# A change to a kernel

A Trainium2 kernel in Tile for eight cores. Each change is traced through the code before it is run; then its result is given, and at the end why.

## The reference

~~~python
import numpy as np
import jax
import jax.numpy as jnp
def _softmax(x, axis=-1):
    return jax.nn.softmax(x, axis=axis)
def _gelu(x):
    return jax.nn.gelu(x, approximate=True)
def _silu(x):
    return jax.nn.silu(x)
def _sigmoid(x):
    return jax.nn.sigmoid(x)
def _layernorm(x, axis=-1, eps=1e-05):
    m = jnp.mean(x, axis=axis, keepdims=True)
    v = jnp.var(x, axis=axis, keepdims=True)
    return (x - m) / jnp.sqrt(v + eps)
def _scatter_add(tgt, idx, src, axis=0):
    return tgt.at[idx].add(src)
def _segment_sum(src, seg, n):
    return jax.ops.segment_sum(src, seg, n)
kernel_name = 'mk_seq_preln_d1_jaxref_r8_77fbf1'
def setup_float32(seed: int=0):
    np.random.seed(seed)
    _w = jnp.asarray
    def _L0_attn_setup():
        import jax, jax.numpy as jnp
        import numpy as np
        N_HEADS = 16
        key = jax.random.key(0)
        ks = jax.random.split(key, 9)
        B, S, D = (2, 256, 256)
        s = 0.02
        return {'X': jax.random.normal(ks[0], (B, S, D), jnp.float32), 'Wq': jax.random.normal(ks[1], (D, D), jnp.float32) * s, 'bq': jax.random.normal(ks[2], (D,), jnp.float32) * s, 'Wk': jax.random.normal(ks[3], (D, D), jnp.float32) * s, 'bk': jax.random.normal(ks[4], (D,), jnp.float32) * s, 'Wv': jax.random.normal(ks[5], (D, D), jnp.float32) * s, 'bv': jax.random.normal(ks[6], (D,), jnp.float32) * s, 'Wo': jax.random.normal(ks[7], (D, D), jnp.float32) * s, 'bo': jax.random.normal(ks[8], (D,), jnp.float32) * s}
    _L0_attn_in = _L0_attn_setup()
    def _L0_ffn_setup():
        import jax, jax.numpy as jnp
        import numpy as np
        K_TOP = 2
        key = jax.random.key(0)
        k0, k1, k2 = jax.random.split(key, 3)
        B, S, D, E, F = (4, 256, 256, 8, 256)
        x = jax.random.normal(k0, (B, S, D), dtype=jnp.float32)
        Wr = jax.random.normal(k1, (D, E), dtype=jnp.float32) * 0.02
        We = jax.random.normal(k2, (E, D, F), dtype=jnp.float32) * 0.02
        be = jnp.zeros((E, F), dtype=jnp.float32)
        return {'x': x, 'Wr': Wr, 'We': We, 'be': be}
    _L0_ffn_in = _L0_ffn_setup()
    _d = {'L0_attn_X': _L0_attn_in['X'], 'L0_attn_Wq': _L0_attn_in['Wq'], 'L0_attn_bq': _L0_attn_in['bq'], 'L0_attn_Wk': _L0_attn_in['Wk'], 'L0_attn_bk': _L0_attn_in['bk'], 'L0_attn_Wv': _L0_attn_in['Wv'], 'L0_attn_bv': _L0_attn_in['bv'], 'L0_attn_Wo': _L0_attn_in['Wo'], 'L0_attn_bo': _L0_attn_in['bo'], 'L0_ffn_Wr': _L0_ffn_in['Wr'], 'L0_ffn_We': _L0_ffn_in['We'], 'L0_ffn_be': _L0_ffn_in['be']}
    _x0 = _d['L0_attn_X']
    _d['L0_attn_X'] = jax.random.normal(jax.random.fold_in(jax.random.key(0), 1), (1, 2048, 256), dtype=_x0.dtype)
    del _x0
    return _d
def reference_float32(L0_attn_X, L0_attn_Wq, L0_attn_bq, L0_attn_Wk, L0_attn_bk, L0_attn_Wv, L0_attn_bv, L0_attn_Wo, L0_attn_bo, L0_ffn_Wr, L0_ffn_We, L0_ffn_be):
    def _L0_attn_ref(X, Wq, bq, Wk, bk, Wv, bv, Wo, bo):
        import jax, jax.numpy as jnp
        import numpy as np
        N_HEADS = 16
        B, S, D = X.shape
        H = N_HEADS
        d_head = D // H
        scale = jnp.asarray(1.0 / np.sqrt(np.sqrt(d_head)), X.dtype)
        Q = (X @ Wq.T + bq).reshape(B, S, H, d_head) * scale
        K = (X @ Wk.T + bk).reshape(B, S, H, d_head) * scale
        V = (X @ Wv.T + bv).reshape(B, S, H, d_head)
        scores = jnp.einsum('bqhd,bkhd->bhqk', Q, K)
        causal = jnp.tril(jnp.ones((S, S), bool))
        scores = jnp.where(causal[None, None], scores, -jnp.inf)
        attn = jax.nn.softmax(scores.astype(jnp.float32), axis=-1).astype(X.dtype)
        out = jnp.einsum('bhqk,bkhd->bqhd', attn, V).reshape(B, S, D)
        return out @ Wo.T + bo
    def _L0_ffn_ref(x, Wr, We, be):
        import jax, jax.numpy as jnp
        import numpy as np
        K_TOP = 2
        logits = jnp.einsum('bsd,de->bse', x, Wr)
        w, sel = jax.lax.top_k(logits, K_TOP)
        w = jax.nn.softmax(w, axis=-1)
        E = We.shape[0]
        gate = jnp.einsum('bsk,bske->bse', w, jax.nn.one_hot(sel, E, dtype=w.dtype))
        out = jnp.zeros(x.shape[:2] + (We.shape[2],), dtype=x.dtype)
        for e in range(E):
            out = out + gate[..., e:e + 1] * (jnp.einsum('bsd,df->bsf', x, We[e]) + be[e])
        return out
    x = L0_attn_X
    x = x + _L0_attn_ref(_layernorm(x, axis=-1), L0_attn_Wq, L0_attn_bq, L0_attn_Wk, L0_attn_bk, L0_attn_Wv, L0_attn_bv, L0_attn_Wo, L0_attn_bo)
    x = x + _L0_ffn_ref(_layernorm(x, axis=-1), L0_ffn_Wr, L0_ffn_We, L0_ffn_be)
    return x
_drawn_inputs = setup_float32
def setup_float32(seed=0):
    import zlib
    import numpy as np
    out = dict(_drawn_inputs(seed))
    spreads = {'L0_ffn_be': (0.0, 0.1)}
    factors = {'L0_attn_Wq': 8.0,
     'L0_attn_bq': 8.0,
     'L0_attn_Wk': 8.0,
     'L0_attn_bk': 8.0,
     'L0_attn_Wv': 4.347,
     'L0_attn_bv': 2.722}
    for name, (base, spread) in spreads.items():
        noise = np.random.default_rng([zlib.crc32(name.encode()), seed]).standard_normal(out[name].shape)
        drawn = base * np.exp(spread * noise) if base else spread * noise
        out[name] = jnp.asarray(drawn.astype(out[name].dtype))
    for name, factor in factors.items():
        out[name] = (out[name] * factor).astype(out[name].dtype)
    return out
def setup_inputs():
    return {k: jnp.asarray(v).astype(jnp.bfloat16) for k, v in setup_float32(0).items()}
def reference(**inputs):
    out = reference_float32(**{k: v.astype(jnp.float32) for k, v in inputs.items()})
    return jax.tree.map(lambda v: v.astype(jnp.bfloat16), out)
~~~

## The kernel

This version passes the check below. Parts that the changes do not touch are left out, as marked.

~~~python
import math
from concourse import bass, mybir
from concourse.libnrt import CoreAddress, get_dma_mask_from_physical, logical_to_physical_core_id
F32 = mybir.dt.float32
BF16 = mybir.dt.bfloat16
F16 = mybir.dt.float16
I32 = mybir.dt.int32
ACT = mybir.ActivationFunctionType
ALU = mybir.AluOpType
S, D, H, DH, E = 2048, 256, 16, 16, 8
P = 128
EPS = 1e-5
NEG = -1.0e9
SHIFT = 45.0
DEN_LO, DEN_HI = 1.2e-32, 1.0e33
SAFE = P
def input_shard_spec():
    return {}
def kernel(tc, ins, outs):
    nc = tc.nc
    X = ins["L0_attn_X"][0]
    out = outs[0]
# ... lines 23 to 25 left out
    with (
        tc.sbuf_pool(name="const", bufs=1) as cp,
        tc.sbuf_pool(name="work", bufs=2) as wp,
        tc.psum_pool(name="sc", bufs=2) as scp,
        tc.psum_pool(name="oa", bufs=1) as oap,
        tc.psum_pool(name="wk", bufs=2) as wkp,
    ):
        with tc.manual_schedule():
            body(tc, nc, X, out, (Wq, Wk, Wv, Wo), (bq, bv, bo), (Wr, We, be), cp, wp, scp, oap, wkp)
def body(tc, nc, X, out, attn_w, attn_b, ffn, cp, wp, scp, oap, wkp):
    Wq, Wk, Wv, Wo = attn_w
    bq, bv, bo = attn_b
    Wr, We, be = ffn
    V, A, G, T, SP = nc.vector, nc.scalar, nc.gpsimd, nc.tensor, nc.sync
    A.preload_act_table_set("natural_log_exp_and_others")
    xq = [cp.tile([P, D], BF16, name=f"xq{t}") for t in range(2)]
    xk = [cp.tile([P, 4, D], BF16, name="xk0")]
    xs = {n: cp.tile([P, D], BF16, name="xs" + n) for n in ("near", "far")}
    w_sb = {n: cp.tile([P, 2, D], BF16, name=f"w{n}") for n in "qkvo"}
    bqc = cp.tile([P, 2], BF16, name="bqc")
    bvb = cp.tile([P, D], BF16, name="bvb")
    boT = cp.tile([P, 2], BF16, name="boT")
    bo_z = cp.tile([P, D], BF16, name="bo_z")
    wr_sb = cp.tile([P, 2, E], BF16, name="wr_sb")
    we_sb = cp.tile([P, 2, E, D], BF16, name="we_sb")
    be_sb = cp.tile([2 * E, D], BF16, name="be_sb")
    sel = cp.tile([2 * E, E, P], F16, name="sel")
# ... lines 53 to 55 left out
    def wsrc(w):
        return w.rearrange("(a p) d -> p a d", p=P)
# ... lines 58 to 63 left out
    SP.dma_start(out=bqc[:], in_=bq.rearrange("(a p) -> p a", p=P))
    SP.dma_start(out=xs["near"][:], in_=X[bass.ds(pid * 64 + S // 4, P), :])
    SP.dma_start(out=w_sb["v"][:], in_=wsrc(Wv))
    SP.dma_start(out=xq[1][:], in_=Xq[bass.ds(pid, 1)][0, 1])
    SP.dma_start(out=bvb[:], in_=bv.partition_broadcast(P))
    SP.dma_start(out=xs["far"][:], in_=X[bass.ds(pid * P + S // 2, P), :])
    SP.dma_start(out=w_sb["o"][:], in_=wsrc(Wo))
    SP.dma_start(out=boT[:], in_=bo.rearrange("(a p) -> p a", p=P))
# ... lines 72 to 75 left out
    warm = cp.tile([P, 512], BF16, name="warm")
    G.memset(warm[:], 0.0)
    identf = cp.tile([P, P], F16, name="identf")
    identb = cp.tile([P, P], BF16, name="identb")
# ... lines 80 to 83 left out
    epst = cp.tile([P, 1], F32, name="epst")
    mhalf = cp.tile([P, 1], F32, name="mhalf")
    half = cp.tile([P, 1], F32, name="half")
    for tile, value in ((epst, EPS), (mhalf, -0.5), (half, 0.5)):
        G.memset(tile[:], value)
    hsel = cp.tile([P, 4, 1], F32, name="hsel")
# ... lines 90 to 96 left out
    bqf = cp.tile([P, 2], F32, name="bqf")
    W0 = P + 8
    mt = cp.tile([P, W0], F32, name="mt")
    kind = cp.tile([P, P], BF16, name="kind")
    qind = cp.tile([P, 4, 16], BF16, name="qind")
# ... lines 102 to 112 left out
    vp = [cp.tile([P, 4, H, 32], BF16, name="vp0")]
    kT_own = {n: cp.tile([P, 2, P], F16, name="kT_own_" + n) for n in xs}
    vp_own = {n: cp.tile([P, H, 32], BF16, name="vp_own_" + n) for n in xs}
    kT_all = {n: cp.tile([P, 8, 2 * P], F16, name="kT_all_" + n) for n in xs}
    vp_all = {n: cp.tile([P, 8, H * 32], BF16, name="vp_all_" + n) for n in xs}
    kT_of = {n: t[:].rearrange("p j (c k) -> p j c k", c=2) for n, t in kT_all.items()}
    vp_of = {n: t[:].rearrange("p j (h d) -> p j h d", d=32) for n, t in vp_all.items()}
    for views in (kT_of, vp_of):
        views["near"] = views["near"].rearrange("p (j two) a b -> p j two a b", two=2)[:, :, 0]
    mine = [cp.tile([P, D], BF16, name=f"mine{t}") for t in range(2)]
    every = [cp.tile([P, 7, D], BF16, name=f"every{t}") for t in range(2)]
    V.memset(vp[0][:, :, :, 16:32], 1.0)
    row0 = cp.tile([P, P], BF16, name="row0")
    ones = cp.tile([P, 1], F16, name="ones")
    G.memset(ones[:], 1.0)
    ok = [cp.tile([P, 4, 4, 1], F16, name=f"ok{t}") for t in range(2)]
    flag = [cp.tile([1, 1], I32, name=f"flag{t}") for t in range(2)]
    wT = {n: cp.tile([P, 2, D], BF16, name=f"wT{n}") for n in "qkvo"}
    def transpose_w(n, eng, early=False):
        if early:
            ps = scp.tile([P, 2, 2, D], BF16, name="sc")[:, 0]
        else:
            ps = wkp.tile([P, 2, D], BF16, name="wk")[:]
        for a in range(2):
            for b in range(2):
                T.transpose(ps[:, b, a * P:(a + 1) * P], w_sb[n][:, a, b * P:(b + 1) * P], identb[:])
        evac(eng, wT[n][:], ps)
    def evac(eng, dst, src):
        if eng is A:
            A.copy(out=dst, in_=src)
        else:
            V.tensor_copy(out=dst, in_=src)
    def stats(*pairs):
        sts = [wp.tile([P, 6], F32, name="st1", bufs=8) for _ in pairs]
        for st, (_, src) in zip(sts, pairs):
            V.bn_stats(out=st[:], in_=src)
        for st, (dst, _) in zip(sts, pairs):
            V.bn_aggr(out=dst, in_=st[:])
    class Norm:
        def __init__(self, n, name):
            self.mv = cp.tile([P, n, 2], F32, name="mv" + name)
            self.r = cp.tile([P, n], F32, name="r" + name)
            self.nm = cp.tile([P, n], F32, name="n" + name)
        def rstd_part(self, lo, hi):
            r = self.r[:, lo:hi]
            G.tensor_scalar(out=r, in0=self.mv[:, lo:hi, 1], scalar1=EPS, scalar2=None, op0=ALU.add)
            G.tensor_tensor(out=r, in0=r, in1=mhalf[:].to_broadcast([P, hi - lo]), op=ALU.pow)
        def nmr(self):
            G.tensor_tensor(out=self.nm[:], in0=self.mv[:, :, 0], in1=self.r[:], op=ALU.mult)
            G.tensor_scalar(out=self.nm[:], in0=self.nm[:], scalar1=-1.0, scalar2=None, op0=ALU.mult)
        def rstd(self, eng=G):
            if eng is G:
                self.rstd_part(0, self.mv.shape[1])
            else:
                A.activation(self.r[:], self.mv[:, :, 1], ACT.Ln, bias=epst[:, 0:1])
                A.activation(self.r[:], self.r[:], ACT.Exp, scale=-0.5)
        def apply(self, eng, i, dst, src):
            if eng is G:
                G.tensor_scalar(out=dst, in0=src, scalar1=self.r[:, i:i + 1], scalar2=self.nm[:, i:i + 1],
                                op0=ALU.mult, op1=ALU.add)
            else:
                eng.tensor_scalar(out=dst, in0=src, scalar1=self.mv[:, i, 0:1], scalar2=self.r[:, i:i + 1],
                                  op0=ALU.subtract, op1=ALU.mult)
# ... lines 176 to 180 left out
    xqh = [cp.tile([P, D], F16, name=f"xqh{t}") for t in range(2)]
    xqT = [cp.tile([P, 2, P], F16, name=f"xqT{t}") for t in range(2)]
    qz = [[cp.tile([P, 4, P], F16, name=f"qz{t}{ch}") for ch in range(2)] for t in range(2)]
    def q_T(t):
        ps = wkp.tile([P, 2, P], F16, name="wk")
        for b in range(2):
            T.transpose(ps[:, b, :], xqh[t][:, b * P:(b + 1) * P], identf[:])
        V.tensor_copy(out=xqT[t][:], in_=ps[:])
    def q_proj(t):
        ps = wkp.tile([P, 2, 1, P], F32, name="wk")
        for ch in range(2):
            for b in range(2):
                T.matmul(ps[:, ch, 0, :], lhsT=wT["q"][:, b, ch * P:(ch + 1) * P], rhs=xqT[t][:, b, :],
                         start=(b == 0), stop=(b == 1))
        return ps
    def q_pad(t, ch, ps):
        V.scalar_tensor_tensor(
            out=qz[t][ch][:], in0=ps[:, ch].to_broadcast([P, 4, P]), scalar=bqf[:, ch:ch + 1],
            in1=hsel[:].to_broadcast([P, 4, P]), op0=ALU.add, op1=ALU.mult)
    xh = [[cp.tile([P, D], F16, name=f"xh{j}") for j in range(4 * q, 4 * q + 4)] for q in range(1)]
    xT = [cp.tile([P, 2, 4 * P], F16, name=f"xT{q}") for q in range(1)]
    kT = [cp.tile([P, 2, 4 * P], F16, name=f"kT{q}") for q in range(1)]
    def key_T(q, lo, hi, eng=V):
        n = hi - lo
        ps = wkp.tile([P, 2, n * P], F16, name="wk")
        for i in range(n):
            for b in range(2):
                T.transpose(ps[:, b, i * P:(i + 1) * P], xh[q][lo + i][:, b * P:(b + 1) * P], identf[:])
        evac(eng, xT[q][:, :, lo * P:hi * P], ps[:])
    def key_k(q, ch, lo=0, hi=4, eng=V):
        chs = [ch] if ch is not None else [0, 1]
        n = hi - lo
        ps = wkp.tile([P, len(chs), n * P], F32, name="wk")
        for i, c in enumerate(chs):
            for b in range(2):
                T.matmul(ps[:, i], lhsT=wT["k"][:, b, c * P:(c + 1) * P], rhs=xT[q][:, b, lo * P:hi * P],
                         start=(b == 0), stop=(b == 1))
        evac(eng, kT[q][:, chs[0]:chs[-1] + 1, lo * P:hi * P], ps[:])
    def key_v(q, lo, hi):
        n = hi - lo
        ps = wkp.tile([P, n, H, DH], F32, name="wk")
        for i in range(n):
            for b in range(2):
                T.matmul(ps[:, i], lhsT=xT[q][:, b, (lo + i) * P:(lo + i + 1) * P], rhs=wT["v"][:, b, :],
                         start=(b == 0), stop=(b == 1))
        V.tensor_tensor(
            out=vp[q][:, lo:hi, :, 0:16], in0=ps[:],
            in1=bvb[:].rearrange("p (o h d) -> p o h d", o=1, d=DH).to_broadcast([P, n, H, DH]), op=ALU.add)
    xh_own = {n: cp.tile([P, D], F16, name="xh_own_" + n) for n in xs}
    xT_own = {n: cp.tile([P, 2, P], F16, name="xT_own_" + n) for n in xs}
    def own_stats(n):
        stats((n_own[n].mv[:, 0, :], xs[n][:]))
        n_own[n].rstd()
        G.memset(vp_own[n][:, :, 16:32], 1.0)
    def own_norm(n):
        n_own[n].apply(V, 0, xh_own[n][:], xs[n][:])
    def own_T(n):
        ps = wkp.tile([P, 2, P], F16, name="wk")
        for b in range(2):
            T.transpose(ps[:, b, :], xh_own[n][:, b * P:(b + 1) * P], identf[:])
        V.tensor_copy(out=xT_own[n][:], in_=ps[:])
    def own_k(n):
        ps = wkp.tile([P, 2, P], F32, name="wk")
        for c in range(2):
            for b in range(2):
                T.matmul(ps[:, c], lhsT=wT["k"][:, b, c * P:(c + 1) * P], rhs=xT_own[n][:, b, :],
                         start=(b == 0), stop=(b == 1))
        V.tensor_copy(out=kT_own[n][:], in_=ps[:])
    def own_v(n):
        ps = wkp.tile([P, H, DH], F32, name="wk")
        for b in range(2):
            T.matmul(ps[:], lhsT=xT_own[n][:, b, :], rhs=wT["v"][:, b, :], start=(b == 0), stop=(b == 1))
        V.tensor_tensor(out=vp_own[n][:, :, 0:16], in0=ps[:], in1=bvb[:].rearrange("p (h d) -> p h d", d=DH),
                        op=ALU.add)
    spin_ps = []
    def spin(n, width=512):
        ps = spin_ps[-1]
        for _ in range(n * 512 // width):
            T.matmul(ps[:, 0:width], lhsT=warm[:, 0:P], rhs=warm[:, 0:width], start=True, stop=True,
                     skip_group_check=True)
    def keep_warm(n, tile):
        for _ in range(n):
            T.matmul(tile[:, 2:4], lhsT=warm[:, 0:P], rhs=warm[:, 0:256].rearrange("p (a b) -> p a b", a=2),
                     start=False, stop=True, skip_group_check=True)
    spin_ps.append(oap.tile([P, 4, P], F32, name="oacc1")[:].rearrange("p a b -> p (a b)"))
    spin(5, 64)
    stats((n_first.mv[:, 1, :], xk[0][:, 0, :]))
    transpose_w("q", A, True)
    stats((n_first.mv[:, 0, :], xq[0][:]))
    n_first.rstd(A)
    transpose_w("k", A, True)
    stats((n_k1.mv[:, 0, :], xk[0][:, 1, :]))
    n_k1.rstd()
    n_k1.nmr()
    n_k1.apply(G, 0, xh[0][1][:], xk[0][:, 1, :])
    spin(2, 128)
    n_first.apply(V, 0, xqh[0][:], xq[0][:])
    n_first.apply(V, 1, xh[0][0][:], xk[0][:, 0, :])
    stats((n_k0.mv[:, 0, :], xk[0][:, 2, :]))
    q_T(0)
    key_T(0, 0, 1, A)
    stats((n_k0.mv[:, 1, :], xk[0][:, 3, :]))
    n_k0.rstd()
    spin(2, 128)
    ps_q = q_proj(0)
    q_pad(0, 0, ps_q)
# ... lines 287 to 291 left out
    SP.dma_start(out=bo_z[0:1, :], in_=bo.unsqueeze(0))
    spin(2, 128)
    cen = cp.tile([P, 2, D], BF16, name="cen")
    ov = out[0].rearrange("(t p c) d -> t p c d", t=2, c=8)
    opened = {}
    colls = {
        "keys": tc.collective(replica_groups=[list(range(8))], sems=2,
                              shared_outs=[d[n][:] for n in xs for d in (kT_all, vp_all)]),
        "rows": tc.collective(replica_groups=[list(range(8))], sems=2, shared_outs=[e[:] for e in every]),
    }
    def open_coll(name):
        opened[name] = colls[name].__enter__()
    def close_coll(name):
        colls[name].__exit__(None, None, None)
    def zero_slots(t):
        G.memset(every[t][:], 0.0)
    increments = {n: 0 for n in xs}
    def share_k(n):
        cc = opened["keys"]
        increments[n] += cc.remote_dma_broadcast_einops(
            kT_all[n][:], kT_own[n][:].rearrange("p c k -> p (c k)"), remote_sem=cc.sems[n == "far"],
            repeat="R p f -> S p R f")
    def share_v(n):
        cc = opened["keys"]
        increments[n] += cc.remote_dma_broadcast_einops(
            vp_all[n][:], vp_own[n][:].rearrange("p h d -> p (h d)"), remote_sem=cc.sems[n == "far"],
            repeat="R p f -> S p R f")
    def receive(n):
        cc = opened["keys"]
        cc.wait_inc(cc.sems[n == "far"], increments[n], acquire=[kT_all[n][:], vp_all[n][:]])
    def centering():
        G.memset(cen[:], -1.0 / D)
        for a in range(2):
            G.affine_select(out=cen[:, a], in_=cen[:, a], compare_op=ALU.not_equal, fill=1.0 - 1.0 / D, base=P * a,
                            pattern=[[-1, D]], channel_multiplier=1)
    def selectors():
        G.memset(sel[:], 0.0)
        G.affine_select(out=sel[:], in_=sel[:], compare_op=ALU.not_equal, fill=1.0, base=-E,
                        pattern=[[-1, E], [0, P]], channel_multiplier=1)
    def send(t):
        cc = opened["rows"]
        for arm in tc.SwitchCoreId([mybir.EngineType.Pool], n=128):
            rank = arm.logical % 8
            base = arm.logical - rank
            dst = logical_to_physical_core_id(base, arm.node_id_4)
            if rank:
                peer = CoreAddress.from_physical(dst)
                cc.remote_dma(
                    every[t][:, rank - 1, :], mine[t][:], remote_sem=cc.sems[t], pid=peer.pnc,
                    routing_id=peer.rid, dma_engine_mask=get_dma_mask_from_physical(arm.pa.phys, dst))
            else:
                cc.wait_entry_barrier(synchronizes=[every[t][:]])
                inc = 0
                for r in range(1, 8):
                    src = logical_to_physical_core_id(base + r, arm.node_id_4)
                    inc += get_dma_mask_from_physical(src, dst).bit_count()
                cc.wait_inc(cc.sems[t], inc, acquire=[every[t][:]])
    oacc = [oap.tile([P, 4, P], F32, name=f"oacc{t}") for t in range(2)]
    def head_of(g, m):
        return (g // 2) * 8 + 2 * m + (g % 2)
    def one(t, j):
        w = P - max(16 * j - P * t, 0)
        return [(t, j, w, (0, 1))] if w <= 64 else [(t, j, w, (0,)), (t, j, w, (1,))]
    def mix(*blocks):
        return [u for b in blocks for u in b]
    units = mix(*[one(0, j) for j in range(4)], *[one(1, j) for j in range(3)])
    units += mix(one(1, 3), *[one(0, j) for j in range(4, 8)], *[one(1, j) for j in (4, 5, 6, 7, 8, 9, 10, 11, 14, 15, 12, 13)])
    n_u = len(units)
    ptiles = {}
    def scores(u):
        t, j, w, chs = units[u]
        q, jj = divmod(j, 4)
        diag = j >= 8 * t
        ps = scp.tile([P, 2, 512], F32, name="sc")
        for ci, ch in enumerate(chs):
            for rt in range(2):
                rows = slice(64 * rt, 64 * rt + 64)
                o = ps[:, rt, ci * 4 * w:(ci + 1) * 4 * w].rearrange("p (a w) -> p a w", w=w)
                if j < 4:
                    keys = kT[0][rows, ch, jj * P:(jj + 1) * P]
                else:
                    keys = kT_of["near"][rows, j - 4, ch, :] if j < 8 else kT_of["far"][rows, j - 8, ch, :]
                T.matmul(o, lhsT=keys, rhs=qz[t][ch][rows, :, P - w:P],
                         start=(ci == 0), stop=not diag, skip_group_check=True)
                if diag:
                    T.matmul(o[:, :, 0:16], lhsT=kind[rows, :], rhs=qind[rows, :, :],
                             start=False, stop=True, skip_group_check=True)
        units_ps[u] = ps
        if u >= 2:
            exps(u)
    units_ps = {}
    def exps(u):
        t, j, w, chs = units[u]
        ps = units_ps.pop(u)
        n = len(chs)
        pt = wp.tile([P, 2, 4 * n * w], BF16, name="pt", bufs=10)
        A.activation(pt[:], ps[:, :, 0:4 * n * w], ACT.Exp, scale=0.25, bias=-SHIFT)
        ptiles[u] = pt
    started = set()
    def pv(u):
        t, j, w, chs = units[u]
        q, jj = divmod(j, 4)
        pt = ptiles.pop(u)
        if j < 4:
            vals = vp[0][:, j]
        else:
            vals = vp_of["near"][:, j - 4] if j < 8 else vp_of["far"][:, j - 8]
        for ci, ch in enumerate(chs):
            for gi in range(2):
                for m in range(4):
                    rt, a = m // 2, 2 * (m % 2) + gi
                    key = (t, m)
                    lo = ci * 4 * w + a * w
                    T.matmul(oacc[t][32 * m:32 * m + 32, 2 * ch + gi, P - w:P],
                             lhsT=vals[:, head_of(2 * ch + gi, m), :], rhs=pt[:, rt, lo:lo + w],
                             start=key not in started, stop=True, skip_group_check=True)
                    started.add(key)
    class Tail:
        def __init__(self, t, tag=""):
            self.t = t
            self.tag = tag
            mk = lambda shape, dt, name: cp.tile(shape, dt, name=f"{name}_{t}{tag}")
# ... lines 414 to 428 left out
            self.num = mk([P, E], F32, "num")
            self.ng = 2 * E if not t and not tag else E
            self.numS = mk([P, self.ng], F16, "numS")
            self.den = mk([P, 1], F32, "den")
            self.rd = mk([P, 1], F32, "rd")
            self.gT = mk([self.ng, P], F16, "gT")
        def norm(self, b0, b1, tr=None):
            t, n = self.t, b1 - b0
            given = tr is not None
            if not given:
                tr = cp.tile([P, 4, n, 32], F32, name=f"tr{t}{b0}")
            rec = cp.tile([P, 4, n, 1], F32, name=f"rec{t}{b0}{self.tag}")
            on = cp.tile([P, 2, n, 2, 16], BF16, name=f"on{t}{b0}{self.tag}")
            if given:
                pass
            elif n == 4:
                V.transpose(out=tr[:].rearrange("p g b r -> p (g b r)"),
                            in_=oacc[t][:].rearrange("p g q -> p (g q)"))
            else:
                V.transpose(out=tr[:].rearrange("p g b r -> p g (b r)"), in_=oacc[t][:, :, 32 * b0:32 * b1])
            V.reciprocal(out=rec[:], in_=tr[:, :, :, 16:17])
            self.tr[b0] = tr
            for gp in range(2):
                V.tensor_tensor(
                    out=on[:, gp].rearrange("p b g d -> p g b d"), in0=tr[:, 2 * gp:2 * gp + 2, :, 0:16],
                    in1=rec[:, 2 * gp:2 * gp + 2].to_broadcast([P, 2, n, 16]), op=ALU.mult)
            if n == 4:
                V.transpose(out=self.oT[:].rearrange("p g q -> p (g q)"),
                            in_=on[:].rearrange("p h b g d -> p (h b g d)"))
            else:
                V.transpose(out=self.oT[:, :, 32 * b0:32 * b1], in_=on[:].rearrange("p h b g d -> p h (b g d)"))
        def check(self, b0, b1):
            den = self.tr[b0][:, :, :, 16:17]
            dst = ok[self.t][:, :, b0:b1]
            V.scalar_tensor_tensor(out=dst, in0=den, scalar=DEN_HI, in1=den, op0=ALU.min, op1=ALU.is_equal)
            V.scalar_tensor_tensor(out=dst, in0=den, scalar=DEN_LO, in1=dst, op0=ALU.is_ge, op1=ALU.mult)
        def pre_outT(self, pool, name):
            self.psT_t = pool.tile([P, 4, P], F32, name=name)
            self.psT = self.psT_t[:, 0:2]
            for b in range(2):
                sl = slice(b * P, (b + 1) * P)
                T.matmul(self.psT[:, b], lhsT=xqc[self.t][:, sl], rhs=identf[:], start=(b == 0), stop=False,
                         skip_group_check=True)
                for a in range(2):
                    T.matmul(self.psT[:, b], lhsT=cen[:, a, sl], rhs=boT[:, a:a + 1].to_broadcast([P, P]),
                             start=False, stop=False, skip_group_check=True)
        def projT(self):
            for b in range(2):
                for gp in range(2):
                    T.matmul(self.psT[:, b], lhsT=woc[:, gp, b * P:(b + 1) * P], rhs=self.oT[:, gp, :],
                             start=False, stop=(gp == 1), skip_group_check=True)
        def evacT(self, eng=V):
            evac(eng, self.x2T[:], self.psT)
        def pre_out(self, ps):
            self.psa = ps
            T.matmul(self.psa, lhsT=identb[:], rhs=xq[self.t][:], start=True, stop=False)
            T.matmul(self.psa, lhsT=row0[:], rhs=bo_z[:], start=False, stop=False)
        def proj(self):
            for gp in range(2):
                T.matmul(self.psa, lhsT=self.oT[:, gp, :], rhs=wT["o"][:, gp, :], start=False, stop=(gp == 1))
        def stat(self):
            stats((self.mv[:], self.psa))
        def keep(self, eng=V):
            evac(eng, self.x2[:], self.psa)
        def rstd(self, eng=G):
            if eng is A:
                A.activation(self.ve[:], self.mv[:, 1:2], ACT.Ln, bias=epst[:, 0:1])
                A.activation(self.rs[:], self.ve[:], ACT.Exp, scale=-0.5)
                A.activation(self.sd[:], self.ve[:], ACT.Exp, scale=0.5)
                return
            G.tensor_scalar(out=self.ve[:], in0=self.mv[:, 1:2], scalar1=EPS, scalar2=None, op0=ALU.add)
            for out, power in ((self.rs, mhalf), (self.sd, half)):
                G.tensor_tensor(out=out[:], in0=self.ve[:], in1=power[:], op=ALU.pow)
        def logits(self):
            ps = wkp.tile([P, 64], F32, name="wk")
            self.psl = ps[:, 0:E]
            self.psg = ps[0:1, 16:32]
            for b in range(2):
                T.matmul(self.psl, lhsT=self.x2T[:, b, :], rhs=wr_sb[:, b, :],
                         start=(b == 0), stop=(b == 1))
        def count(self):
            T.matmul(self.psg, lhsT=ones[:], rhs=ok[self.t][:].rearrange("p g b o -> p (g b o)"),
                     start=True, stop=True)
        def guard(self):
            V.tensor_reduce(out=flag[self.t][:], in_=self.psg, op=ALU.min, axis=mybir.AxisListType.X)
        def route_a(self):
            V.max(out=self.mx[:], in_=self.psl)
            V.tensor_scalar(out=self.sub[:, 0:E], in0=self.psl, scalar1=self.mx[:, 0:1], scalar2=None,
                            op0=ALU.subtract)
            V.tensor_scalar(out=self.top[:, 0:2], in0=self.mx[:, 0:2], scalar1=self.mx[:, 0:1], scalar2=None,
                            op0=ALU.subtract)
            V.match_replace(out=self.rep[:], in_to_replace=self.top[:], in_values=self.sub[:], imm_value=2.0)
        def route_b(self):
            A.activation(self.el[:], self.sub[:, 0:E], ACT.Exp, scale=self.rs[:, 0:1])
        def route_c(self):
            V.scalar_tensor_tensor(out=self.num[:], in0=self.rep[:, 0:E], scalar=2.0, in1=self.el[:],
                                   op0=ALU.is_equal, op1=ALU.mult)
            G.tensor_tensor(out=self.numS[:, 0:E], in0=self.num[:], in1=self.sd[:].to_broadcast([P, E]), op=ALU.mult)
            if self.ng > E:
                G.tensor_copy(out=self.numS[:, E:self.ng], in_=self.num[:])
        def route_d(self):
            V.tensor_reduce(out=self.den[:], in_=self.num[:], op=ALU.add, axis=mybir.AxisListType.X)
            V.reciprocal(out=self.rd[:], in_=self.den[:])
            V.tensor_tensor(out=self.rd[:], in0=self.rd[:], in1=self.rs[:], op=ALU.mult)
        def gate_T(self, eng=V, ps=None):
            if ps is None:
                ps = wkp.tile([self.ng, P], F16, name="wk")[:]
            T.transpose(ps, self.numS[:], identf[:])
            evac(eng, self.gT[:], ps)
        def expert_mm(self, ep, ps):
            for b in range(2):
                T.matmul(ps, lhsT=self.x2T[:, b, :],
                         rhs=we_sb[:, b, 2 * ep:2 * ep + 2, :].rearrange("p e f -> p (e f)"),
                         start=(b == 0), stop=(b == 1))
        def bias_mm(self, ps, start=True):
            T.matmul(ps, lhsT=self.gT[:], rhs=be_sb[0:self.ng], start=start, stop=True, skip_group_check=True)
    woc = cp.tile([P, 2, D], F16, name="woc")
    xqc = [cp.tile([P, D], F16, name=f"xqc{t}") for t in range(2)]
    nmean = [cp.tile([P, 1], F32, name=f"nmean{t}") for t in range(2)]
    def center_x(t):
        mean = (n_first if t == 0 else n_q1).mv[:, 0, 0:1]
        G.tensor_scalar(out=nmean[t][:], in0=mean, scalar1=-1.0, scalar2=None, op0=ALU.mult)
        G.tensor_scalar(out=xqc[t][:], in0=xq[t][:], scalar1=nmean[t][:, 0:1], scalar2=None, op0=ALU.add)
    def center_w():
        ps = wkp.tile([P, 2, D], F32, name="wk")
        for b in range(2):
            for a in range(2):
                T.matmul(ps[:, b], lhsT=w_sb["o"][:, a, b * P:(b + 1) * P], rhs=cen[:, a], start=(a == 0),
                         stop=(a == 1))
        V.tensor_copy(out=woc[:], in_=ps[:])
    tails = [Tail(0), Tail(1)]
    t0, t1 = tails
    def projT_of(tl):
        tl.pre_outT(oap, "oacc0")
        tl.projT()
        tl.evacT()
    def proj_of(tl):
        tl.pre_out(wkp.tile([P, D], F32, name="wk")[:])
        tl.proj()
        tl.stat()
        tl.keep()
    def logits_of(tl):
        tl.logits()
        if not tl.tag:
            tl.count()
        tl.route_a()
        if not tl.tag:
            tl.guard()
    def gates_of(tl):
        tl.route_b()
        tl.route_c()
        tl.route_d()
    def bias_of(tl):
        ps = wkp.tile([P, D], F32, name="wk")
        tl.bias_mm(ps[:])
        if tl.t and tl.tag:
            V.tensor_tensor(out=gsum[0], in0=ps[:], in1=tl.acc[:], op=ALU.add)
            V.tensor_copy(out=t1.rd[:], in_=tl.rd[:])
            V.tensor_copy(out=t1.x2[:], in_=tl.x2[:])
            return
        nxt = wp.tile([P, D], F32, name="acc")
        V.tensor_tensor(out=nxt[:], in0=ps[:], in1=tl.acc[:], op=ALU.add)
        V.scalar_tensor_tensor(out=mine[tl.t][:], in0=nxt[:], scalar=tl.rd[:, 0:1], in1=tl.x2[:],
                               op0=ALU.mult, op1=ALU.add)
    def expert_of(tl, ep):
        ps_t = oap.tile([P, 4, P], F32, name=f"oacc{1 - tl.t if tl.tag else 0}")
        ps = ps_t[:].rearrange("p a b -> p (a b)").rearrange("p (e f) -> p e f", f=D)
        tl.expert_mm(ep, ps.rearrange("p e f -> p (e f)"))
        for k in range(2):
            e = 2 * ep + k
            nxt = wp.tile([P, D], F32, name="acc")
            if e == 0:
                V.tensor_scalar(out=nxt[:], in0=ps[:, k, :], scalar1=tl.num[:, 0:1], scalar2=None, op0=ALU.mult)
            else:
                V.scalar_tensor_tensor(out=nxt[:], in0=ps[:, k, :], scalar=tl.num[:, e:e + 1], in1=tl.acc[:],
                                       op0=ALU.mult, op1=ALU.add)
            tl.acc = nxt
    gb = cp.tile([P, E, 1, P], F16, name="gb")
    xg = cp.tile([P, E, 2, P], F16, name="xg")
    t0_ps = []
    def gates_over_rows(lo):
        ps = wkp.tile([P, 4, 1, P], F32, name="wk")
        for e in range(lo, lo + 4):
            T.matmul(ps[:, e - lo, 0], lhsT=sel[:, e], rhs=t0.gT[:], start=True, stop=True)
        V.tensor_copy(out=gb[:, lo:lo + 4], in_=ps[:])
    def gate_inputs(lo):
        V.tensor_tensor(out=xg[:, lo:lo + 4], in0=t0.x2T[:].unsqueeze(1).to_broadcast([P, 4, 2, P]),
                        in1=gb[:, lo:lo + 4].to_broadcast([P, 4, 2, P]), op=ALU.mult)
    def gated_bias():
        tile = oap.tile([P, 4, P], F32, name="oacc0")
        t0_ps.extend((tile[:].rearrange("p a b -> p (a b)")[:, 0:D], tile))
        t0.bias_mm(t0_ps[0])
    def gated_experts(lo):
        for e in range(lo, lo + 2):
            for b in range(2):
                T.matmul(t0_ps[0], lhsT=xg[:, e, b, :], rhs=we_sb[:, b, e, :], start=False,
                         stop=(e == E - 1 and b == 1), skip_group_check=True)
    def gated_sum():
        V.scalar_tensor_tensor(out=mine[0][:], in0=t0_ps[0], scalar=t0.rd[:, 0:1], in1=t0.x2[:],
                               op0=ALU.mult, op1=ALU.add)
    def exact(t):
        with tc.sbuf_pool(name=f"exact{t}", bufs=1) as xp:
            exact_body(t, xp)
    def exact_body(t, xp):
        wide = (t + 1) * 1024
        mtx = xp.tile([P, wide + 8], F32, name=f"mtx{t}")
        mask = xp.tile([P, wide], F32, name=f"mask{t}")
        G.memset(mtx[:], 0.0)
        G.affine_select(out=mtx[:], in_=mtx[:], compare_op=ALU.is_ge, fill=NEG, base=7 + 1024 * t,
                        pattern=[[-1, wide + 8]], channel_multiplier=8)
        G.tensor_copy(out=mask[:], in_=mtx[:, bass.ds(7 - gpid, wide)])
        qa = xp.tile([P, 2, 4, P], F16, name=f"qa{t}")
        for ch in range(2):
            G.tensor_copy(out=qa[:, ch], in_=qz[t][ch][:])
        tr = cp.tile([P, 4, 4, 32], F32, name=f"trx{t}")
        scx = scp.tile([P, 2, 512], F32, name="sc")
        with tc.For_i(0, 2) as ch:
            with tc.For_i(0, 2) as gi:
                qs = xp.tile([P, 2, 1, P], F16, name=f"qs{t}")
                ks = xp.tile([P, 1, wide], F16, name=f"ks{t}")
                vs = xp.tile([P, wide // P, 1, 4, 1, 32], BF16, name=f"vs{t}")
                for i in range(2):
                    G.tensor_copy(out=qs[:, i], in_=qa[:, bass.ds(ch, 1), bass.ds(2 * i + gi, 1), :])
                for i in range(wide // 512):
                    if i == 0:
                        G.tensor_copy(out=ks[:, :, 0:512], in_=kT[0][:, bass.ds(ch, 1), :])
                        v_of = vp[0][:]
                    else:
                        n, lo = ("near", 0) if i == 1 else ("far", 4 * i - 8)
                        for j in range(4):
                            at_j = (4 * i + j) * P
                            G.tensor_copy(out=ks[:, :, at_j:at_j + P], in_=kT_of[n][:, lo + j, bass.ds(ch, 1), :])
                        v_of = vp_of[n][:, lo:lo + 4]
                    G.tensor_copy(
                        out=vs[:, 4 * i:4 * i + 4],
                        in_=v_of.rearrange("p j (h m l) d -> p j h m l d", h=2, m=4)[
                            :, :, bass.ds(ch, 1), :, bass.ds(gi, 1), :])
                acc = oap.tile([P, 4, P], F32, name=f"oacc{1 - t}")
                for m in range(4):
                    rt = m // 2
                    rows = slice(64 * rt, 64 * rt + 64)
                    sx = xp.tile([P, wide], F32, name=f"sx{t}")
                    for i in range(t + 1):
                        ps = scx
                        for k in range(2):
                            T.matmul(ps[:, k], lhsT=qs[rows, m % 2, 0, :],
                                     rhs=ks[rows, 0, 512 * (2 * i + k):512 * (2 * i + k + 1)], start=True, stop=True)
                        V.tensor_tensor(
                            out=sx[:, 1024 * i:1024 * i + 1024], in0=ps[:].rearrange("p a b -> p (a b)"),
                            in1=mask[:, 1024 * i:1024 * i + 1024], op=ALU.add)
                    top = xp.tile([P, 1], F32, name="topx")
                    V.tensor_reduce(out=top[:], in_=sx[:], op=ALU.max, axis=mybir.AxisListType.X)
                    V.tensor_scalar(out=top[:], in0=top[:], scalar1=-0.25, scalar2=None, op0=ALU.mult)
                    px = xp.tile([P, wide], BF16, name=f"px{t}")
                    A.activation(px[:], sx[:], ACT.Exp, scale=0.25, bias=top[:, 0:1])
                    for i in range(wide // 512):
                        ps = wkp.tile([P, 4, P], BF16, name="wk")
                        for k in range(4):
                            T.transpose(ps[:, k], px[:, 512 * i + P * k:512 * i + P * k + P], identb[:])
                        pT = xp.tile([P, 4, P], BF16, name="pTx")
# ... lines 689 to 694 left out
        tl = Tail(t, "x")
        tl.norm(0, 4, tr)
        tl.pre_outT(oap, f"oacc{1 - t}")
        tl.projT()
        tl.evacT()
        proj_of(tl)
        tl.rstd()
        logits_of(tl)
        gates_of(tl)
        for ep in range(4):
            expert_of(tl, ep)
        tl.gate_T()
        bias_of(tl)
    five = (mybir.EngineType.SP, mybir.EngineType.PE, mybir.EngineType.DVE, mybir.EngineType.Activation, mybir.EngineType.Pool)
    safe_of = {}
    gsum = []
    def load_flag(t):
        safe_of[t] = nc.values_load(flag[t][:], engines=five, min_val=0, max_val=P)
    def fallback(t):
        safe = safe_of[t]
        with tc.If(safe >= SAFE, preferred_fallthrough_block=False) as is_safe:
            pass
        with is_safe.Else():
            exact(t)
    bg = {}
    def at(p, f, *a):
        bg.setdefault(p, []).append((f, a))
    def q1_proj():
        ps = q_proj(1)
        q_pad(1, 0, ps)
        q_pad(1, 1, ps)
    for u, steps in {
        2: [(own_T, "near"), (q_T, 1)],
        3: [(own_k, "near"), (q1_proj,), (share_k, "near")],
        5: [(own_v, "near"), (share_v, "near")],
        6: [(key_v, 0, 0, 2), (own_stats, "far")],
        7: [(key_v, 0, 2, 4), (own_norm, "far")],
        9: [(own_T, "far")],
        10: [(own_k, "far"), (share_k, "far")],
        11: [(own_v, "far"), (share_v, "far"), (centering,), (center_x, 0)],
        12: [(transpose_w, "o", V), (receive, "near"), (selectors,), (center_x, 1)],
        14: [(center_w,)],
        19: [(t0.norm, 0, 4), (t0.check, 0, 4)],
        21: [(projT_of, t0)],
        22: [(proj_of, t0), (t0.rstd,)],
        23: [(logits_of, t0), (receive, "far")],
        24: [(t0.route_b,)],
        25: [(t0.route_c,), (t0.route_d,), (close_coll, "keys")],
        26: [(t0.gate_T,), (zero_slots, 0), (zero_slots, 1), (open_coll, "rows")],
        27: [(gates_over_rows, 0), (gate_inputs, 0), (gates_over_rows, 4), (gate_inputs, 4)],
        28: [(gated_bias,)],
        29: [(gated_experts, 0)],
        30: [(gated_experts, 2)],
        31: [(gated_experts, 4)],
        32: [(gated_experts, 6), (gated_sum,), (load_flag, 0)],
        35: [(t1.norm, 0, 2), (t1.check, 0, 2)],
    }.items():
        for f, *a in steps:
            at(u, f, *a)
    scores(0)
    exps(0)
    key_T(0, 1, 2)
    spin(1, 128)
    scores(1)
    exps(1)
    for i in (2, 3):
        n_k0.apply(V, i - 2, xh[0][i][:], xk[0][:, i, :])
    key_k(0, None, 1, 2)
    open_coll("keys")
    stats((n_q1.mv[:, 0, :], xq[1][:]))
    n_q1.rstd()
    own_stats("near")
    scores(2)
    key_T(0, 2, 4)
    transpose_w("v", V)
    spin(1, 128)
    scores(3)
    key_k(0, 0, 2, 4)
    key_k(0, 1, 2, 4)
    own_norm("near")
    n_q1.apply(V, 0, xqh[1][:], xq[1][:])
    lagging = {2: (), 3: (), 4: (), 5: (), 6: (), 7: (0, 1), 8: (2, 3), 9: (4, 5), 10: (6,), 11: (7, 8),
               12: (9, 10), 13: (11, 12), 14: (13, 14)}
    for u in range(2, n_u):
        if u + 2 < n_u:
            scores(u + 2)
        if u == n_u - 2:
            spin_ps.append(wkp.tile([P, 512], F32, name="wk")[:])
            spin(3)
        for v in lagging.get(u, (u,)):
            pv(v)
        if u == n_u - 2:
            spin(2)
        for f, a in bg.pop(u, []):
            f(*a)
        if 21 <= u < 29:
            keep_warm(2, t0.psT_t if u < 28 else t0_ps[1])
    t1.pre_outT(oap, "oacc0")
    t1.pre_out(scp.tile([P, 2, 512], F32, name="sc")[:, 0, 0:D])
    t1.norm(2, 4)
    fallback(0)
    send(0)
    SP.dma_start(out=ov[0][:, 0:1], in_=mine[0][:].rearrange("p (o d) -> p o d", o=1))
    SP.dma_start(out=ov[0][:, 1:8], in_=every[0][:])
    keep_warm(5, t1.psT_t)
    t1.proj()
    t1.projT()
    t1.stat()
    t1.evacT(A)
    t1.check(2, 4)
    t1.rstd(A)
    t1.logits()
    def bank(ps):
        return ps.rearrange("p (e f) -> p e f", f=D)
    pse = []
    for ep in range(4):
        if ep == 2:
            ps = oap.tile([P, 4, P], F32, name="oacc0")[:].rearrange("p a b -> p (a b)")
        elif ep == 1:
            ps = scp.tile([P, 2, 512], F32, name="sc")[:, 0]
        else:
            ps = wkp.tile([P, 512], F32, name="wk")[:]
        pse.append(bank(ps))
        if ep == 3:
            t1.route_b()
            t1.keep(A)
            t1.route_c()
            t1.guard()
        t1.expert_mm(ep, ps)
        if ep == 0:
            t1.route_a()
            t1.count()
    gsum.append(oap.tile([P, 4, P], F32, name="oacc1")[:].rearrange("p a b -> p (a b)")[:, 0:D])
    tmp = [cp.tile([P, D], BF16, name=f"tmp{e}") for e in range(E)]
    gT_ps = scp.tile([P, 2, 1024], F16, name="sc")[0:E, 0, 0:P]
    T.transpose(gT_ps, t1.numS[:], identf[:])
    for k in range(4):
        ea, ev = (0, 1, 4, 5)[k], (2, 3, 6, 7)[k]
        A.activation(tmp[ea][:], pse[ea // 2][:, ea % 2, :], ACT.Copy, scale=t1.num[:, ea:ea + 1])
        V.tensor_scalar(out=tmp[ev][:], in0=pse[ev // 2][:, ev % 2, :], scalar1=t1.num[:, ev:ev + 1], scalar2=None,
                        op0=ALU.mult)
        if k == 1:
            A.copy(out=t1.gT[:], in_=gT_ps)
        for e in (ea, ev):
            T.matmul(gsum[0], lhsT=identb[:], rhs=tmp[e][:], start=(k == 0 and e == ea), stop=(e == 7),
                     skip_group_check=True)
        if k == 2:
            t1.bias_mm(gsum[0], start=False)
    load_flag(1)
    t1.route_d()
    fallback(1)
    V.scalar_tensor_tensor(out=mine[1][:], in0=gsum[0], scalar=t1.rd[:, 0:1], in1=t1.x2[:],
                           op0=ALU.mult, op1=ALU.add)
    send(1)
    close_coll("rows")
    SP.dma_start(out=ov[1][:, 0:1], in_=mine[1][:].rearrange("p (o d) -> p o d", o=1))
    SP.dma_start(out=ov[1][:, 1:8], in_=every[1][:])
~~~

## The check

Each version is built for the chip and then run in the instruction-level simulator with its race detector on. The run must end, and the outputs must be finite and agree with the reference within bounds. A version can fail by a data race, a semaphore race, a deadlock, NaN or inf, wrong values, a read of memory that it has not written, or a refusal by the build. The simulator fills memory that was never written with NaN and refuses most reads of bytes that still belong to an earlier tile. Tile gives a tile its slot at its first write; tiles of one tag take their slots in the order in which the code first writes them, while other ready work may be reordered; a deadlock over slots is found when the kernel is built.

## Change 1, to the kernel above

~~~diff
--- before.py
+++ after.py
@@ -355,7 +355,7 @@
     def mix(*blocks):
         return [u for b in blocks for u in b]
     units = mix(*[one(0, j) for j in range(4)], *[one(1, j) for j in range(3)])
-    units += mix(one(1, 3), *[one(0, j) for j in range(4, 8)], *[one(1, j) for j in (4, 5, 6, 7, 8, 9, 10, 11, 14, 15, 12, 13)])
+    units += mix(*[one(0, j) for j in range(4, 8)], one(1, 3), *[one(1, j) for j in (4, 5, 6, 7, 8, 9, 10, 11, 14, 15, 12, 13)])
     n_u = len(units)
     ptiles = {}
     def scores(u):
@@ -558,12 +558,16 @@
         V.tensor_copy(out=woc[:], in_=ps[:])
     tails = [Tail(0), Tail(1)]
     t0, t1 = tails
+    def pre_outT_of(tl):
+        tl.pre_outT(oap, "oacc0")
+    def pre_out_of(tl):
+        tl.pre_out(wkp.tile([P, D], F32, name="wk")[:])
     def projT_of(tl):
-        tl.pre_outT(oap, "oacc0")
         tl.projT()
         tl.evacT()
     def proj_of(tl):
-        tl.pre_out(wkp.tile([P, D], F32, name="wk")[:])
+        if tl.tag:
+            pre_out_of(tl)
         tl.proj()
         tl.stat()
         tl.keep()
@@ -618,8 +622,8 @@
         tile = oap.tile([P, 4, P], F32, name="oacc0")
         t0_ps.extend((tile[:].rearrange("p a b -> p (a b)")[:, 0:D], tile))
         t0.bias_mm(t0_ps[0])
-    def gated_experts(lo):
-        for e in range(lo, lo + 2):
+    def gated_experts(lo, hi):
+        for e in range(lo, hi):
             for b in range(2):
                 T.matmul(t0_ps[0], lhsT=xg[:, e, b, :], rhs=we_sb[:, b, e, :], start=False,
                          stop=(e == E - 1 and b == 1), skip_group_check=True)
@@ -723,34 +727,30 @@
         ps = q_proj(1)
         q_pad(1, 0, ps)
         q_pad(1, 1, ps)
-    for u, steps in {
-        2: [(own_T, "near"), (q_T, 1)],
-        3: [(own_k, "near"), (q1_proj,), (share_k, "near")],
-        5: [(own_v, "near"), (share_v, "near")],
-        6: [(key_v, 0, 0, 2), (own_stats, "far")],
-        7: [(key_v, 0, 2, 4), (own_norm, "far")],
-        9: [(own_T, "far")],
-        10: [(own_k, "far"), (share_k, "far")],
-        11: [(own_v, "far"), (share_v, "far"), (centering,), (center_x, 0)],
-        12: [(transpose_w, "o", V), (receive, "near"), (selectors,), (center_x, 1)],
-        14: [(center_w,)],
-        19: [(t0.norm, 0, 4), (t0.check, 0, 4)],
-        21: [(projT_of, t0)],
-        22: [(proj_of, t0), (t0.rstd,)],
-        23: [(logits_of, t0), (receive, "far")],
-        24: [(t0.route_b,)],
-        25: [(t0.route_c,), (t0.route_d,), (close_coll, "keys")],
-        26: [(t0.gate_T,), (zero_slots, 0), (zero_slots, 1), (open_coll, "rows")],
-        27: [(gates_over_rows, 0), (gate_inputs, 0), (gates_over_rows, 4), (gate_inputs, 4)],
-        28: [(gated_bias,)],
-        29: [(gated_experts, 0)],
-        30: [(gated_experts, 2)],
-        31: [(gated_experts, 4)],
-        32: [(gated_experts, 6), (gated_sum,), (load_flag, 0)],
-        35: [(t1.norm, 0, 2), (t1.check, 0, 2)],
+    for p, (mid, end) in {
+        1: ([(own_T, "near"), (q_T, 1)], [(own_k, "near"), (q1_proj,), (share_k, "near")]),
+        2: ([(own_v, "near"), (share_v, "near")], []),
+        3: ([(key_v, 0, 0, 2), (own_stats, "far")], [(key_v, 0, 2, 4), (own_norm, "far")]),
+        4: ([(own_T, "far")], []),
+        5: ([(own_k, "far"), (share_k, "far")], [(own_v, "far"), (share_v, "far"), (receive, "near"), (centering,),
+             (center_x, 0)]),
+        6: ([(transpose_w, "o", V)], [(selectors,), (center_x, 1)]),
+        7: ([(center_w,)], []),
+        8: ([], [(t0.norm, 0, 4), (t0.check, 0, 4)]),
+        9: ([], [(pre_outT_of, t0), (pre_out_of, t0)]),
+        10: ([(projT_of, t0)], [(proj_of, t0), (t0.rstd,)]),
+        11: ([(logits_of, t0)], [(receive, "far")]),
+        12: ([(t0.route_b,), (t0.route_c,), (t0.route_d,)], [(t0.gate_T,), (close_coll, "keys")]),
+        13: ([(gates_over_rows, 0), (gate_inputs, 0), (gates_over_rows, 4), (gate_inputs, 4)],
+             [(zero_slots, 0), (zero_slots, 1), (open_coll, "rows")]),
+        14: ([(gated_bias,), (gated_experts, 0, 1)], [(gated_experts, 1, 2)]),
+        15: ([(gated_experts, 2, 4)], [(gated_experts, 4, 5)]),
+        16: ([(gated_experts, 5, 7)], [(gated_experts, 7, 8), (gated_sum,), (load_flag, 0)]),
+        17: ([], [(t1.norm, 0, 2), (t1.check, 0, 2)]),
     }.items():
-        for f, *a in steps:
-            at(u, f, *a)
+        for part, steps in enumerate((mid, end)):
+            for f, *a in steps:
+                at(2 * p + part, f, *a)
     scores(0)
     exps(0)
     key_T(0, 1, 2)
@@ -773,22 +773,25 @@
     key_k(0, 1, 2, 4)
     own_norm("near")
     n_q1.apply(V, 0, xqh[1][:], xq[1][:])
-    lagging = {2: (), 3: (), 4: (), 5: (), 6: (), 7: (0, 1), 8: (2, 3), 9: (4, 5), 10: (6,), 11: (7, 8),
-               12: (9, 10), 13: (11, 12), 14: (13, 14)}
-    for u in range(2, n_u):
-        if u + 2 < n_u:
-            scores(u + 2)
-        if u == n_u - 2:
+    lagging = {1: (), 2: (), 3: (0, 1), 4: (2, 3, 4), 5: (5, 6, 7, 8), 6: (9, 10, 11, 12, 13)}
+    for p in range(1, n_u // 2):
+        for u in (2 * p + 2, 2 * p + 3):
+            if u < n_u:
+                scores(u)
+            if u % 2 == 0:
+                for f, a in bg.pop(2 * p, []):
+                    f(*a)
+                if 10 <= p < n_u // 2 - 2:
+                    keep_warm(2, t0_ps[1] if t0_ps else t0.psT_t)
+        if p == n_u // 2 - 1:
             spin_ps.append(wkp.tile([P, 512], F32, name="wk")[:])
             spin(3)
-        for v in lagging.get(u, (u,)):
-            pv(v)
-        if u == n_u - 2:
-            spin(2)
-        for f, a in bg.pop(u, []):
+        for u in lagging.get(p, (2 * p, 2 * p + 1)):
+            pv(u)
+            if u == n_u - 2:
+                spin(2)
+        for f, a in bg.pop(2 * p + 1, []):
             f(*a)
-        if 21 <= u < 29:
-            keep_warm(2, t0.psT_t if u < 28 else t0_ps[1])
     t1.pre_outT(oap, "oacc0")
     t1.pre_out(scp.tile([P, 2, 512], F32, name="sc")[:, 0, 0:D])
     t1.norm(2, 4)
~~~

### Trace

1. The diff in order.
 - `units`: one(1,3) moves behind one(0,4..7). This changes which index names which (t, j), so the order of `sc`, `pt` and `oacc` accesses changes.
 - `pre_outT_of`, `pre_out_of`: split out of `projT_of` and `proj_of`. They touch tags `oacc0` and `wk`.
 - `proj_of`: calls `pre_out_of` only if `tl.tag`.
 - `gated_experts(lo, hi)`: explicit upper bound, on the bank behind `t0_ps[0]`.
 - Schedule table: keyed by pair p with a mid and an end list, stored at 2p and 2p+1.
 - Main loop: walks pairs, with a new `lagging` and a moved `keep_warm`.

2. Unit numbering. For t=0, j=0..3 have w=128,112,96,80, giving two units each (0–7). For t=1, j=0..2 give 8–13. Then one(0,4..7), with w=64,48,32,16, is one unit each: 14–17. one(1,3) is 18, 19. one(1,4..11) gives 20–35, and j=14,15,12,13 give 36–39. So n_u=40 and p runs 1..19.

3. Is every unit scored and consumed once? Before the loop, scores 0–3 are issued. Trip p=1 does 4 and 5, p=10 does 22 and 23, p=18 does 38 and 39; p=19 has u=40, 41 and skips. For pv: p=3 takes 0,1; p=4 takes 2,3,4; p=5 takes 5–8; p=6 takes 9–13; p=7 takes 14,15 by default; p=19 takes 38,39. Complete, with no index twice.

4. Does `pt` with bufs=10 run out? Each `scores(u)` for u>=2 calls `exps(u)` at once. After p=1 six tiles are live, after p=2 eight, and `scores(9)` in p=3 makes ten, before pv(0) and pv(1). At p=4, tiles 10 and 11 take the slots of 0 and 1, whose pv is already in the program. At p=5, 12 and 13 take those of 2 and 3. At p=6, 14 and 15 take those of 4 and 5, consumed at p=5. Every slot's last reader is written before the next claimant, so no cycle forms.

5. Bg keys: `at(2 * p + part, ...)` is popped by `bg.pop(2*p, [])` when u is even, even if u >= n_u, and by `bg.pop(2*p + 1, [])`. Table keys 1..17 all lie in the loop, so no step is dropped.

6. Early producers. `qz[1]` comes from `q1_proj` at p=1 end; the first t=1 scores, unit 8, come at p=3. `key_v(0,0,2)` is at p=3 mid, ahead of pv(0) and pv(1) (j=0). `key_v(0,2,4)` is at p=3 end; pv(4), the first with j=2, is at p=4. Writers come first.

7. Could a near or far score read slots before arrival? Near now begins at unit 14, scored at p=6 as u=2p+2. `receive("near")` is at p=5 end, after `share_k` (p=1) and `share_v` (p=2) have both added to `increments["near"]`. Far begins with (1,8) at unit 28, scored at p=13; `receive("far")` is at p=11 end, with both far shares at p=5. The two use separate semaphores, `cc.sems[n == "far"]`, so far increments cannot satisfy the near wait. Every core issues its near shares before its near wait, so cores do not wait in a circle. `close_coll("keys")` (p=12) follows both receives, and `open_coll("rows")` (p=13) follows the two `zero_slots`.

8. Is oacc[0] final when `t0.norm(0, 4)` reads it? The last t=0 unit is 17, and pv(16), pv(17) run at p=8. The norm is at p=8 end, after them. Units 18 and later write oacc[1]. The start flags still go to unit 0 and unit 8, once per (t, m), on separate quadrants.

9. Bank of `oacc0`. `pre_outT_of` at p=9 end claims the slot after the norm's transpose, the last reader. Its operands are ready: `cen` and `xqc[0]` from p=5 end. `projT` at p=10 mid needs `woc` (p=7 mid) and `oT` (p=8 end). Between open and close, nothing else writes that bank: `keep_warm` starts at p=10, behind `bg.pop(20)`, and touches only columns 2:4 with start=False. The Trainium skill's PSUM page says first_mm clears a bank's bits, not its data, and that a matmul without it accumulates or overwrites element by element; columns 0:2 therefore stay intact.

10. Does `keep_warm` collide with a reader of the same bank? `evacT` on VectorE and `gated_sum` read columns of the same tile that `keep_warm` writes beside. The Trainium skill's PSUM page makes a PE write against a VectorE read of one bank and quadrant an error. Both are accesses to one tile (`t0_ps[0]` is a view of `tile`), and Tile orders two engines on the same bank of one tensor, so each pair is semaphored.

11. Which tile does `keep_warm` get? For p=10..13 `t0_ps` is empty, so it is `psT_t`, set at p=9. At p=14 `gated_bias` runs in the mid list just before, so it is `t0_ps[1]`, and no stale `psT_t` write follows the new claim. The last call in the loop is p=17; the next `oacc0` claimant, `t1.pre_outT`, comes after the loop.

12. The `gated_experts` ranges (0,1),(1,2),(2,4),(4,5),(5,7),(7,8) cover 0..7 once. `gated_bias` opens the bank with start=True; the interleaved `keep_warm` has start=False, so no partial sum loses its bits. `gated_sum` follows e=7.

13. `wk` with two slots: `psa` is claimed at p=9 end and finished by `stat` and `keep` at p=10 end. p=10 mid claims no `wk`. The next claim, `logits` at p=11, finds a slot. In `exact_body`, the Tail with tag "x" still gets its `pre_out` through `if tl.tag`; its `pre_outT` is explicit there. t1 calls both itself. (exact_body is partly left out; its printed calls suffice.)

14. Route steps: `rstd` p=10, `logits_of` p=11 mid, `route_b/c/d` p=12 mid, `gate_T` p=12 end, `gates_over_rows` p=13. All follow the data, and `load_flag(0)` at p=16 follows `guard`.

15. `t1.norm(0, 2)` at p=17 end reads columns 0:64. pv(34), pv(35) (j=11) are done, and units 36–39 have w<=64, so they write columns 64 and up. The tail `spin` placement at unit 38 matches its wk claim.

16. Weighing: no place failed. The riskiest new access is near data scored at unit 14, closed by `(receive, "near")` in the end list of p=5; next is `keep_warm` inside the expert accumulation, closed by start=False and columns 2:4. The forecast is that the version passes.

Verdict before the run: it passes the check (chance of passing: 90 in 100).

### Result

The version passed the check.

## Why change 1 passed

A near version gave wrong values:

~~~text
AssertionError: relative error 8.386200e-02 > 2e-2
assert 0.08386200403011804 < 0.02
~~~

From that version to this one:

~~~diff
--- before.py
+++ after.py
@@ -774,5 +774,5 @@
     own_norm("near")
     n_q1.apply(V, 0, xqh[1][:], xq[1][:])
-    lagging = {1: (), 2: (), 3: (0, 1), 4: (2, 3, 4), 5: (5, 6, 7), 6: (8, 9, 10, 11)}
+    lagging = {1: (), 2: (), 3: (0, 1), 4: (2, 3, 4), 5: (5, 6, 7, 8), 6: (9, 10, 11, 12, 13)}
     for p in range(1, n_u // 2):
         for u in (2 * p + 2, 2 * p + 3):
@@ -782,4 +782,6 @@
                 for f, a in bg.pop(2 * p, []):
                     f(*a)
+                if 10 <= p < n_u // 2 - 2:
+                    keep_warm(2, t0_ps[1] if t0_ps else t0.psT_t)
         if p == n_u // 2 - 1:
             spin_ps.append(wkp.tile([P, 512], F32, name="wk")[:])
~~~

The easiest place to break is the hand-written `lagging` table, because `for u in lagging.get(p, (2 * p, 2 * p + 1))` falls back to 14 and 15 at p=7 whether or not 0 to 13 have all been consumed. The passing entries `5: (5, 6, 7, 8), 6: (9, 10, 11, 12, 13)` close that gap: every unit from 0 to 39 reaches `pv` once.

The near version ends with `6: (8, 9, 10, 11)`. Units 12 and 13 are scored and exponentiated, but never passed to `pv`. They are (t=1, j=2) with ch 0 and ch 1, each of width 128. So query tile 1 loses one block of 128 keys from both numerator and denominator in `oacc[1]`. The sums stay finite, the `check` bounds can still hold, and the output is off: "relative error 8.386200e-02 > 2e-2". No data is missing for the schedule, so nothing hangs.

The other differing line, `keep_warm(2, t0_ps[1] if t0_ps else t0.psT_t)`, adds products of a zero `warm` into columns `2:4` only, which nobody reads, so it cannot explain the error. The rule comes from the code: each unit's probabilities must be accumulated exactly once.

On a chip. No chip run of this version is shown, and a pass in the simulator leaves that open.

The trace in hindsight. Step 3 decided it: its recount finds every unit 0 to 39 in `pv` once, including "p=6 takes 9–13", the exact entry that the near version lacks.

Step 4 is false in "those of 4 and 5, consumed at p=5": the table has `4: (2, 3, 4)`, so unit 4 is consumed at p=4 and only unit 5 at p=5; the slot argument stands.

Step 7 is true but loose in "before its near wait", if `receive` is taken for that wait: `wait_inc` in `receive` only declares a count and executes nothing; the reads of the near buffers, first at unit 14, do the waiting. Its conclusion holds, since both near shares are issued by p=2.

Step 16 named near data as the riskiest place, whereas the near run broke on `pv` coverage. The pass settles the slot and `wk` doubts at the build, and the `oacc0` doubts in the simulator only.

To carry over. When a loop over work units is regrouped and a hand-written table delays some of them, list every unit index that the table and the default cover, and check that each appears exactly once before the default takes over.
